# A change to a kernel

A Trainium2 kernel in Tile for eight cores. Each change is traced through the code before it is run; then its result is given, and at the end why.

## The inputs

From the reference program:

~~~python
kernel_name = 'mk_prb_d1_jaxref_r4_d312bd'
~~~

The reference program's inputs, by name, type and shape, before any split over the cores:

~~~text
L0_attn_x: bfloat16 [8, 1024, 256]
L0_attn_Wq: bfloat16 [256, 256]
L0_attn_Wk: bfloat16 [256, 256]
L0_attn_Wv: bfloat16 [256, 256]
L0_attn_Wo: bfloat16 [256, 256]
L0_ffn_col_emb: bfloat16 [16, 256]
L0_ffn_gate_w1: bfloat16 [256, 128]
L0_ffn_gate_b1: bfloat16 [128]
L0_ffn_gate_w2: bfloat16 [128, 16]
L0_ffn_gate_b2: bfloat16 [16]
L0_ffn_W_cols: bfloat16 [16, 256, 64]
L0_ffn_b_cols: bfloat16 [16, 64]
L0_ffn_proj_w: bfloat16 [1024, 256]
L0_ffn_proj_b: bfloat16 [256]
L0_ffn_ln_g: bfloat16 [256]
L0_ffn_ln_b: bfloat16 [256]
~~~

## The kernel

This version passes the check below.

~~~python
import numpy as np
import concourse.bass as bass
from concourse import mybir
from concourse.libnrt import (
    PhysicalAddress,
    get_dma_mask_from_physical,
    logical_to_physical_core_id,
)
BF = mybir.dt.bfloat16
F32 = mybir.dt.float32
F16 = mybir.dt.float16
AF = mybir.ActivationFunctionType
OP = mybir.AluOpType
AX = mybir.AxisListType
ET = mybir.EngineType
SHIFT = 40.0
SUM_LO = 1e-32
SUM_HI = 1e35
def input_shard_spec():
    return {"L0_attn_x": (("core_a", "core_b", "hbm"), None, None)}
def _rope_tables():
    inv = 1.0 / 10000.0 ** (np.arange(0, 16, 2, dtype=np.float64) / 16)
    ang = np.outer(np.arange(1024, dtype=np.float64), inv)
    full = np.concatenate([ang, ang], axis=1).T
    full = np.tile(full, (8, 1))
    return np.stack([np.cos(full), np.sin(full)], axis=1).astype(np.float16)
def _ident_rot():
    import ml_dtypes
    m = np.zeros((128, 256), np.float32)
    m[:, :128] = np.eye(128)
    for p in range(128):
        i = p % 16
        if i < 8:
            m[p + 8, 128 + p] = -1.0
        else:
            m[p - 8, 128 + p] = 1.0
    return m.astype(ml_dtypes.bfloat16)
def _masks():
    m = np.zeros((128, 10), np.float32)
    for p in range(128):
        m[p, (p // 16) % 2] = 1.0
        m[p, 2 + p // 16] = 1.0
    return m
def _steps():
    steps = []
    for g in range(2):
        for m in range(2):
            for kb in range(6):
                steps.append(("A", 2 * g + m, [(0, g, m, 1, kb, max(4, kb), 8 - max(4, kb))]))
            steps.append(("A", 2 * g + m, [(0, g, m, 1, 6, 6, 2), (256, g, m, 1, 7, 7, 1)]))
    for g in range(2):
        for m in range(2):
            steps.append(("B", 4 + g, [(0, g, m, 1, 0, 2, 2), (256, g, m, 1, 1, 2, 2)]))
            steps.append(("B", 4 + g, [(0, g, m, 1, 2, 2, 2), (256, g, m, 1, 3, 3, 1)]))
    steps.append(("D", 6, [(0, 0, 0, 2, 0, 0, 1), (256, 1, 0, 2, 0, 0, 1)]))
    for g in range(2):
        steps.append(("C", 7, [(0, g, 0, 2, 0, 1, 1), (256, g, 0, 2, 1, 1, 1)]))
    return steps
def kernel(tc, ins, outs):
    nc = tc.nc
    out = outs[0]
    I = {k[3:]: v for k, v in ins.items()}
    x = I["attn_x"]
    cs_d = nc.inline_tensor(_rope_tables())
    ir_d = nc.inline_tensor(_ident_rot())
    mk_d = nc.inline_tensor(_masks())
    with (
        tc.sbuf_pool(name="cst", bufs=1) as P1,
        tc.sbuf_pool(name="wk", bufs=3) as P2,
        tc.sbuf_pool(name="pp", bufs=8) as PP,
        tc.psum_pool(name="big", bufs=3) as PB,
        tc.psum_pool(name="av", bufs=1) as PA,
        tc.psum_pool(name="misc", bufs=1) as PM,
    ):
        def sb(shape, dt, name):
            return P1.tile(shape, dt, name=name)
        xs = sb([128, 8, 256], BF, "xs")
        xv = x[0].rearrange("(t p) d -> p t d", p=128)
        ir = sb([128, 256], BF, "ir")
        W = {n: sb([128, 2, 256], BF, n) for n in ("Wq", "Wk", "Wv", "Wo")}
        Wc = sb([128, 2, 16, 64], BF, "Wc")
        wcv = I["ffn_W_cols"][:, :, :].rearrange("c (k p) n -> k p c n", p=128)
        gw1 = sb([128, 2, 128], BF, "gw1")
        b1 = sb([128, 1], BF, "b1")
        bc8 = sb([8, 128], BF, "bc8")
        cs = sb([128, 2, 1024], F16, "cs")
        mk = sb([128, 10], F32, "mk")
        gw2 = sb([128, 16], BF, "gw2")
        ce = sb([16, 256], BF, "ce")
        gb2 = sb([128, 16], BF, "gb2")
        pw = sb([128, 8, 256], BF, "pw")
        bcs = {n: sb([128, 256], BF, n) for n in ("proj_b", "ln_g", "ln_b")}
        def kp(n):
            return I[n][:, :].rearrange("(k p) d -> p k d", p=128)
        nc.sync.dma_start(out=xs[:, 0:4, :], in_=xv[:, 0:4, :])
        nc.sync.dma_start(out=xs[:, 4:8, :], in_=xv[:, 4:8, :])
        nc.gpsimd.dma_start(out=ir[:], in_=ir_d[:, :])
        nc.sync.dma_start(out=W["Wk"][:], in_=kp("attn_Wk"))
        nc.gpsimd.dma_start(out=ce[:], in_=I["ffn_col_emb"][:, :])
        nc.gpsimd.dma_start(out=bc8[:], in_=I["ffn_b_cols"][:, :].rearrange("(j c) n -> j (c n)", c=2))
        nc.gpsimd.dma_start(out=b1[:], in_=I["ffn_gate_b1"][:].unsqueeze(1))
        nc.gpsimd.dma_start(out=mk[:], in_=mk_d[:, :])
        nc.sync.dma_start(out=W["Wq"][:], in_=kp("attn_Wq"))
        nc.sync.dma_start(out=gw1[:], in_=kp("ffn_gate_w1"))
        nc.sync.dma_start(out=Wc[:, 0], in_=wcv[0])
        nc.sync.dma_start(out=Wc[:, 1], in_=wcv[1])
        nc.sync.dma_start(out=cs[:], in_=cs_d[:, :, :])
        nc.sync.dma_start(out=W["Wv"][:], in_=kp("attn_Wv"))
        nc.sync.dma_start(out=W["Wo"][:], in_=kp("attn_Wo"))
        nc.sync.dma_start(out=gw2[:], in_=I["ffn_gate_w2"][:, :])
        nc.sync.dma_start(out=gb2[:], in_=I["ffn_gate_b2"][:].partition_broadcast(128))
        nc.sync.dma_start(out=pw[:], in_=I["ffn_proj_w"][:, :].rearrange("(j p) d -> p j d", p=128))
        for n in ("proj_b", "ln_g", "ln_b"):
            nc.sync.dma_start(out=bcs[n][:], in_=I["ffn_" + n][:].partition_broadcast(128))
        ident = ir[:, 0:128]
        eps = sb([128, 1], F32, "eps")
        nc.vector.memset(eps[:], 1e-5)
        wz = sb([128, 512], BF, "wz")
        nc.vector.memset(wz[:], 0.0)
        va = sb([128, 8, 16, 17], BF, "va")
        nc.gpsimd.memset(va[:, :, :, 16:17], 1.0)
        rank16 = sb([128, 16], F32, "rank16")
        nc.gpsimd.iota(rank16[:], pattern=[[-1, 16]], base=16, channel_multiplier=0, allow_small_or_imprecise_dtypes=True)
        st = sb([128, 8, 6], F32, "st")
        mv = sb([128, 8, 2], F32, "mv")
        rstd = sb([128, 8], F32, "rstd")
        xn = sb([128, 8, 256], BF, "xn")
        xnT = sb([128, 2, 1024], BF, "xnT")
        WT = {n: sb([128, 2, 2, 2, 128], BF, n + "T") for n in ("Wq", "Wk")}
        bcT = sb([128, 8], F32, "bcT")
        hT = sb([128, 1024], BF, "hT")
        ge = sb([128, 8, 1024], BF, "ge")
        kT = sb([128, 2, 1024], BF, "kT")
        qm = sb([128, 2, 2, 1024], BF, "qm")
        junk = sb([128, 256], F32, "junk")
        sums = sb([128, 2, 2], F32, "sums")
        msq = sb([128, 2], F32, "msq")
        nmr = sb([128, 8], F32, "nmr")
        def act_stats(t):
            i = t - 6
            nc.scalar.activation(junk[:], xs[:, t, :], AF.Square, accum_out=sums[:, 1, i:i + 1])
            nc.scalar.activation(junk[:], xs[:, t, :], AF.Identity, accum_out=sums[:, 0, i:i + 1])
        def norm(t):
            nc.vector.tensor_scalar(xn[:, t, :], xs[:, t, :], mv[:, t, 0:1], rstd[:, t:t + 1], OP.subtract, OP.mult)
        def norm_act(t):
            nc.scalar.activation(xn[:, t, :], xs[:, t, :], AF.Identity, bias=nmr[:, t:t + 1], scale=rstd[:, t:t + 1])
        def xn_tr(hf, pool, tag):
            tp = pool.tile([128, 2, 512], BF, name="tp", tag=tag)
            for t in range(4):
                for k in range(2):
                    nc.tensor.transpose(tp[:, k, t * 128:(t + 1) * 128], xn[:, 4 * hf + t, k * 128:(k + 1) * 128], ident)
            tps.append(tp)
        def xn_cp(hf):
            nc.vector.tensor_copy(out=xnT[:, :, 512 * hf:512 * hf + 512], in_=tps[hf][:])
        tps = []
        wps = {}
        def wt(n):
            ps = PB.tile([128, 2, 2, 256], F32, name="wps", tag="big")
            for ki in range(2):
                for do in range(2):
                    nc.tensor.matmul(ps[:, ki, do, :], W[n][:, do, ki * 128:(ki + 1) * 128], ir[:], start=(do == 0), stop=True, skip_group_check=True)
            wps[n] = ps
        def wt_cp(n, eng):
            dst = WT[n][:].rearrange("p a b c d -> p (a b c d)")
            src = wps[n][:].rearrange("p a b c -> p (a b c)")
            if eng is nc.scalar:
                nc.scalar.activation(dst, src, AF.Copy)
            else:
                nc.vector.tensor_copy(out=dst, in_=src)
        def half_mm(dst, w_of_k, c):
            for k in range(2):
                nc.tensor.matmul(dst, w_of_k(k), xnT[:, k, c * 512:(c + 1) * 512], start=(k == 0), stop=(k == 1))
        def rope(n, g, c0, w=512, pool=PB, tag="big"):
            pa = pool.tile([128, 2, w], F32, name="pa", tag=tag)
            cc = slice(c0, c0 + w)
            for r in range(2):
                for k in range(2):
                    first = k == 0 and (w == 512 or r == 0)
                    nc.tensor.matmul(pa[:, r, :], WT[n][:, k, g, r, :], xnT[:, k, cc], start=first, stop=True, skip_group_check=True)
            t1 = P2.tile([128, 2, w], BF, name="t1", tag="t1")
            nc.vector.tensor_tensor(t1[:], pa[:], cs[:, :, cc], OP.mult)
            if n == "Wk":
                nc.vector.tensor_tensor(kT[:, g, cc], t1[:, 0, :], t1[:, 1, :], OP.add)
            else:
                qr = P2.tile([128, w], BF, name="qr", tag="qr")
                nc.vector.tensor_tensor(qr[:], t1[:, 0, :], t1[:, 1, :], OP.add)
                for m in range(2):
                    nc.vector.tensor_scalar(qm[:, g, m, cc], qr[:], mk[:, m:m + 1], None, OP.mult)
        def rope_q(n, g, quarter):
            rope(n, g, 256 * quarter, 256, PM, "misc")
        def gelu_col(j):
            pc = PB.tile([128, 2, 512], F32, name="pc", tag="big")
            for c in range(2):
                half_mm(pc[:, c, :], lambda k: Wc[:, k, 2 * j:2 * j + 2, :].rearrange("p c n -> p (c n)"), c)
            nc.scalar.activation(ge[:, j, :], pc[:].rearrange("p a b -> p (a b)"), AF.Gelu, bias=bcT[:, j:j + 1])
        f = sb([128, 8, 256], F32, "f")
        xT = sb([128, 2, 1024], BF, "xT")
        chT = sb([128, 2, 2, 16], BF, "chT")
        L = sb([128, 8, 16], F32, "L")
        fs = sb([128, 8], F32, "fs")
        wts = sb([128, 8, 16], BF, "wts")
        wT = sb([16, 1024], BF, "wT")
        wbc = sb([128, 8, 1024], BF, "wbc")
        xpb = sb([128, 8, 256], BF, "xpb")
        xlb = sb([128, 8, 256], BF, "xlb")
        wd = nc.dram_tensor("w_bounce", [16, 1024], BF)
        VOT = sb([128, 2, 2, 256], BF, "VOT")
        sq = sb([16, 256], F32, "sq")
        ss = sb([16, 1], F32, "ss")
        rn = sb([16, 1], F32, "rn")
        c1 = sb([16, 256], F32, "c1")
        sm = sb([16, 1], F32, "sm")
        hi = sb([16, 2, 256], BF, "hi")
        fst = sb([128, 8], F32, "fst")
        def bg_v(t2, pool=PM, tag="misc"):
            pv = pool.tile([128, 2, 256], F32, name="pv", tag=tag)
            for t in range(2):
                tt = 2 * t2 + t
                for k in range(2):
                    nc.tensor.matmul(pv[:, t, :], xnT[:, k, tt * 128:(tt + 1) * 128], VOT[:, 0, k, :], start=(t == 0 and k == 0), stop=True, skip_group_check=True)
            nc.vector.tensor_copy(out=va[:, 2 * t2:2 * t2 + 2, :, 0:16], in_=pv[:].rearrange("p t (h d) -> p t h d", d=16))
        def bg_x(hf, pool=PM, tag="misc"):
            tp = pool.tile([128, 2, 512], BF, name="tp2", tag=tag)
            for t in range(4):
                for k in range(2):
                    nc.tensor.transpose(tp[:, k, t * 128:(t + 1) * 128], xs[:, 4 * hf + t, k * 128:(k + 1) * 128], ident)
            nc.vector.tensor_copy(out=xT[:, :, 512 * hf:512 * hf + 512], in_=tp[:])
        def bg_ce(pool, tag):
            tp = pool.tile([128, 2, 2, 16], BF, name="tpc", tag=tag)
            for k in range(2):
                for a in range(2):
                    nc.tensor.transpose(tp[:, k, a, :], hi[:, a, k * 128:(k + 1) * 128], ident[0:16, 0:16])
            nc.vector.tensor_copy(out=chT[:], in_=tp[:])
        def ce_prep():
            nc.vector.tensor_scalar(rn[:], rn[:], 1e-12, None, OP.max)
            nc.vector.reciprocal(out=rn[:], in_=rn[:])
            nc.vector.tensor_scalar(c1[:], ce[:], rn[:], None, OP.mult)
            nc.vector.tensor_reduce(out=sm[:], in_=c1[:], axis=AX.X, op=OP.add)
            nc.vector.tensor_scalar(sm[:], sm[:], 1.0 / 256, None, OP.mult)
            nc.vector.tensor_scalar(c1[:], c1[:], sm[:], None, OP.subtract)
            nc.vector.tensor_copy(out=hi[:, 0, :], in_=c1[:])
            nc.vector.tensor_tensor(hi[:, 1, :], c1[:], hi[:, 0, :], OP.subtract)
            nc.vector.tensor_tensor(fst[:], fst[:], rstd[:], OP.mult)
            nc.vector.tensor_scalar(fst[:], fst[:], 1e-12, None, OP.max)
            nc.vector.reciprocal(out=fst[:], in_=fst[:])
            nc.vector.tensor_tensor(fs[:], fst[:], rstd[:], OP.mult)
        pro = tc.manual_schedule(engines={ET.PE, ET.Activation, ET.DVE})
        pro.__enter__()
        nc.scalar.preload_act_table_set("sqrt_and_others")
        wp = PB.tile([128, 2, 512], F32, name="wp", tag="big")
        for i in range(8):
            nc.tensor.matmul(wp[:, i % 2, :], wz[:, 0:128], wz[:], start=True, stop=True)
        wt("Wk")
        wt("Wq")
        for t in range(6):
            nc.vector.bn_stats(out=st[:, t, :], in_=xs[:, t, :])
            if t:
                nc.vector.bn_aggr(out=mv[:, t - 1, :], in_=st[:, t - 1, :])
        nc.vector.bn_aggr(out=mv[:, 5, :], in_=st[:, 5, :])
        act_stats(6)
        act_stats(7)
        nc.vector.tensor_scalar(mv[:, 6:8, 0], sums[:, 0, :], 1.0 / 256, None, OP.mult)
        nc.vector.tensor_tensor(msq[:], mv[:, 6:8, 0], mv[:, 6:8, 0], OP.mult)
        nc.vector.scalar_tensor_tensor(mv[:, 6:8, 1], sums[:, 1, :], 1.0 / 256, msq[:], OP.mult, OP.subtract)
        nc.scalar.activation(rstd[:], mv[:, :, 1], AF.Sqrt, bias=eps[:])
        nc.vector.reciprocal(out=rstd[:], in_=rstd[:])
        nc.vector.scalar_tensor_tensor(nmr[:, 6:8], mv[:, 6:8, 0], -1.0, rstd[:, 6:8], OP.mult, OP.mult)
        for t in range(6):
            norm(t)
        for t in range(6, 8):
            nc.gpsimd.tensor_scalar(xn[:, t, :], xs[:, t, :], rstd[:, t:t + 1], nmr[:, t:t + 1], OP.mult, OP.add)
        nc.scalar.activation(fst[:], mv[:, :, 1], AF.Sqrt, scale=256.0)
        nc.scalar.activation(junk[0:16, :], ce[:], AF.Square, accum_out=ss[:])
        nc.scalar.activation(rn[:], ss[:], AF.Sqrt)
        nc.scalar.preload_act_table_set("gelu_and_others")
        for i in range(3):
            nc.tensor.matmul(wp[:, i % 2, :], wz[:, 0:128], wz[:], start=True, stop=True)
        xn_tr(0, PM, "misc")
        xn_cp(0)
        xn_tr(1, PA, "av")
        wt_cp("Wk", nc.scalar)
        xn_cp(1)
        wt_cp("Wq", nc.scalar)
        hps = PB.tile([128, 2, 512], F32, name="hps", tag="big")
        half_mm(hps[:, 0, :], lambda k: gw1[:, k, :], 0)
        half_mm(hps[:, 1, :], lambda k: gw1[:, k, :], 1)
        pt = PM.tile([128, 8], BF, name="pt", tag="misc")
        nc.tensor.transpose(pt[:], bc8[:], ident[0:8, 0:8])
        nc.vector.tensor_copy(out=bcT[:], in_=pt[:])
        nc.scalar.activation(hT[:], hps[:].rearrange("p a b -> p (a b)"), AF.Gelu, bias=b1[:])
        gelu_col(0)
        rope("Wk", 0, 0)
        gelu_col(1)
        rope("Wq", 0, 512)
        ce_prep()
        for j in range(2, 8):
            gelu_col(j)
            if j == 7:
                vo = PM.tile([128, 2, 2, 2, 128], BF, name="vo", tag="misc")
                for a, n in enumerate(("Wv", "Wo")):
                    for ki in range(2):
                        for do in range(2):
                            nc.tensor.transpose(vo[:, a, ki, do, :], W[n][:, do, ki * 128:(ki + 1) * 128], ident)
                nc.vector.tensor_copy(out=VOT[:].rearrange("p a b c -> p (a b c)"), in_=vo[:].rearrange("p a b c d -> p (a b c d)"))
        bg_ce(PA, "av")
        bg_v(0, PA, "av")
        bg_v(1)
        pre = nc.scalar.preload_act_table_set("natural_log_exp_and_others")
        pro.__exit__(None, None, None)
        aft = tc.issue_after(pre.ins)
        aft.__enter__()
        gl = sb([128, 8, 16], F32, "gl")
        mx = sb([128, 8], F32, "mx")
        ex = sb([128, 8, 16], F32, "ex")
        eq = sb([128, 8, 16], F32, "eq")
        mr = sb([128, 8], F32, "mr")
        se = sb([128, 8], F32, "se")
        b3 = lambda a: a.unsqueeze(1).to_broadcast([128, 8, 16])
        b8 = lambda a: a.unsqueeze(2).to_broadcast([128, 8, 16])
        pgs = []
        def gate_a(part):
            if part == 0:
                pgs.append(PM.tile([128, 8, 32], F32, name="pg", tag="misc"))
            pg = pgs[0]
            first = part == 0
            for t in range(4 * part, 4 * part + 4):
                tt = slice(t * 128, (t + 1) * 128)
                nc.tensor.matmul(pg[:, t, 16:32], hT[:, tt], gw2[:], start=first, stop=True, skip_group_check=True)
                first = False
                for k in range(2):
                    for a in range(2):
                        nc.tensor.matmul(pg[:, t, 0:16], xT[:, k, tt], chT[:, k, a, :], start=False, stop=True, skip_group_check=True)
            if part == 0:
                return
            nc.vector.tensor_tensor(gl[:], pg[:, :, 16:32], b3(gb2[:]), OP.add)
            nc.vector.tensor_tensor(L[:], pg[:, :, 0:16], b8(fs[:]), OP.mult)
            nc.vector.tensor_scalar(gl[:], gl[:], -43.0, None, OP.max)
        def gate_a2():
            nc.scalar.activation(gl[:], gl[:], AF.Exp, scale=-1.0)
            nc.scalar.activation(gl[:], gl[:], AF.Ln, bias=1.0)
            nc.scalar.activation(gl[:], gl[:], AF.Exp, scale=-1.0)
        def gate_b():
            nc.vector.tensor_tensor(L[:], L[:], gl[:], OP.add)
            nc.vector.tensor_reduce(out=mx[:], in_=L[:], axis=AX.X, op=OP.max)
            nc.vector.tensor_tensor(L[:], L[:], b8(mx[:]), OP.subtract)
            nc.vector.scalar_tensor_tensor(eq[:], L[:], 0.0, b3(rank16[:]), OP.is_ge, OP.mult)
            nc.vector.tensor_reduce(out=mr[:], in_=eq[:], axis=AX.X, op=OP.max)
            nc.vector.tensor_tensor(eq[:], eq[:], b8(mr[:]), OP.is_ge)
        def gate_b2():
            nc.scalar.activation(ex[:], L[:], AF.Exp)
        def gate_c():
            nc.vector.tensor_reduce(out=se[:], in_=ex[:], axis=AX.X, op=OP.add)
            nc.vector.reciprocal(out=se[:], in_=se[:])
            nc.vector.tensor_tensor(wts[:], eq[:], b8(se[:]), OP.mult)
        def bg_w():
            tp = PM.tile([16, 1024], BF, name="tpw", tag="misc")
            for t in range(8):
                nc.tensor.transpose(tp[:, t * 128:(t + 1) * 128], wts[:, t, :], ident)
            nc.vector.tensor_copy(out=wT[:], in_=tp[:])
            nc.sync.dma_start(out=wd[:, :], in_=wT[:])
            for h in (1, 0):
                ts = slice(512 * h, 512 * h + 512)
                for c2 in range(2):
                    nc.sync.dma_start(
                        out=wbc[64 * c2:64 * c2 + 64, :, ts],
                        in_=wd[:, ts].rearrange("(j c) t -> c j t", c=2)[c2].partition_broadcast(64),
                    )
        def bg_comb(h, q):
            ts = slice(512 * h, 512 * h + 512)
            js = slice(2 * q, 2 * q + 2)
            nc.vector.tensor_tensor(ge[:, js, ts], ge[:, js, ts], wbc[:, js, ts], OP.mult)
        def bg_pre(t):
            nc.gpsimd.tensor_tensor(xpb[:, t, :], xn[:, t, :], bcs["proj_b"][:], OP.add)
            nc.gpsimd.tensor_tensor(xlb[:, t, :], xs[:, t, :], bcs["ln_b"][:], OP.add)
        pys = {}
        def bg_y(t, half):
            if half == 0:
                pys[t] = [PM.tile([128, 256], F32, name="py", tag="misc")]
            py = pys[t][0]
            for j in range(4 * half, 4 * half + 4):
                nc.tensor.matmul(py[:], ge[:, j, t * 128:(t + 1) * 128], pw[:, j, :], start=(j == 0), stop=(j == 7))
            if half == 0:
                return
            y = P2.tile([128, 256], F32, name="y", tag="y")
            nc.vector.tensor_tensor(y[:], py[:], xpb[:, t, :], OP.add)
            s6 = P2.tile([128, 6], F32, name="s6", tag="s6")
            m2 = P2.tile([128, 2], F32, name="m2", tag="m2")
            r2 = P2.tile([128, 1], F32, name="r2", tag="r2")
            nc.vector.bn_stats(out=s6[:], in_=y[:])
            nc.vector.bn_aggr(out=m2[:], in_=s6[:])
            pys[t] = (y, m2, r2)
        def bg_r(t):
            y, m2, r2 = pys[t]
            nc.scalar.activation(r2[:], m2[:, 1:2], AF.Ln, bias=eps[:])
            nc.scalar.activation(r2[:], r2[:], AF.Exp, scale=-0.5)
        def bg_z(t):
            y, m2, r2 = pys[t]
            z = P2.tile([128, 256], BF, name="z", tag="z")
            nc.vector.tensor_scalar(z[:], y[:], m2[:, 0:1], r2[:], OP.subtract, OP.mult)
            nc.vector.tensor_tensor(z[:], z[:], bcs["ln_g"][:], OP.mult)
            nc.vector.tensor_tensor(f[:, t, :], z[:], xlb[:, t, :], OP.add)
        o = sb([128, 8, 256], BF, "o")
        rsum = sb([128, 8, 16], F32, "rsum")
        sm2 = sb([128, 2], F32, "sm2")
        okb = sb([128, 1], BF, "okb")
        one = sb([128, 16], BF, "one")
        nc.vector.memset(one[:], 1.0)
        flag = sb([16, 16], F32, "flag")
        flags = sb([16, 8, 16], F32, "flags")
        bad = sb([1, 1], mybir.dt.int32, "bad")
        steps = _steps()
        BASE = {"A": (4, 4), "B": (2, 2), "C": (1, 1), "D": (0, 1)}
        avt = {}
        Ps = {}
        def do_scores(b):
            _, _, items = steps[b]
            for half in range(2):
                sc = PB.tile([128, 2, 512], F32, name="sc", tag="big")
                P = PP.tile([128, 2, 512], BF, name="P", tag="P")
                Ps[b, half] = (sc, P)
                for n, (off, g, m0, nm, kb, qb0, nqb) in enumerate(items):
                    for c in range(2):
                        i = 2 * half + c
                        pr = slice(32 * i, 32 * i + 32)
                        nc.tensor.matmul(
                            sc[:, c, off:off + 128 * nqb * nm],
                            kT[pr, g, kb * 128:(kb + 1) * 128],
                            qm[pr, g, m0:m0 + nm, qb0 * 128:(qb0 + nqb) * 128],
                            start=(n == 0), stop=True, skip_group_check=True,
                            tile_position=(32 * i, 0),
                        )
            w = max(off + 128 * nqb * nm for (off, g, m0, nm, kb, qb0, nqb) in items)
            for half in range(2):
                sc, P = Ps[b, half]
                nc.scalar.activation(P[:, :, 0:w], sc[:, :, 0:w], AF.Exp, bias=-SHIFT, scale=0.25)
                diag = [it for it in items if it[4] == it[5]]
                if len(diag) == 2 and diag[1][0] == 256 and diag[0][3] == 2:
                    diag = [(0, 0, 0, 4, 0, 0, 1)]
                for (off, g, m0, nm, kb, qb0, nqb) in diag:
                    blk = P[:, :, off:off + 128 * nm].rearrange("p b (h q) -> p b h q", h=nm)
                    nc.gpsimd.affine_select(blk, blk, pattern=[[0, 2], [0, nm], [1, 128]], compare_op=OP.is_ge, fill=0.0, base=0, channel_multiplier=-1)
        def do_av(b, half):
            name, grp, items = steps[b]
            base, nq = BASE[name]
            H = {"A": 4, "B": 8, "C": 16, "D": 16}[name]
            first = half == 0 and (b == 0 or steps[b - 1][1] != grp)
            last = half == 1 and (b == len(steps) - 1 or steps[b + 1][1] != grp)
            if first:
                pool, tag = (PM, "misc") if name == "D" else (PA, "av")
                avt[grp] = pool.tile([128, nq, H, 17], F32, name="avp", tag=tag)
            av = avt[grp]
            P = Ps[b, half][1]
            for (off, g, m0, nm, kb, qb0, nqb) in items:
                for c in range(2):
                    i = 2 * half + c
                    for mm in range(nm):
                        h = 8 * g + 2 * i + m0 + mm
                        for q in range(nqb):
                            c0 = off + 128 * (mm * nqb + q)
                            nc.tensor.matmul(
                                av[:, qb0 + q - base, i if H == 4 else h % H, :],
                                P[:, c, c0:c0 + 128],
                                va[:, kb, h, :],
                                start=first, stop=True, skip_group_check=True,
                            )
                            first = False
            if last:
                g = items[0][1]
                hs = {"A": slice(8 * g + items[0][2], 8 * g + 8, 2), "B": slice(8 * g, 8 * g + 8), "C": slice(0, 16), "D": slice(0, 16)}[name]
                rec = P2.tile([128, nq, H], F32, name="rec", tag="rec")
                rs = rsum[:, base:base + nq, hs]
                nc.vector.tensor_scalar(rs, av[:, :, :, 16], 1e-36, None, OP.max)
                nc.vector.reciprocal(out=rec[:], in_=rs)
                dst = o[:, base:base + nq, :].rearrange("p t (h d) -> p t h d", d=16)[:, :, hs, :]
                nc.vector.tensor_tensor(dst, av[:, :, :, 0:16], rec[:].unsqueeze(3).to_broadcast([128, nq, H, 16]), OP.mult)
        PIECES = {"A0": (4, 5), "A1": (6, 7), "B": (2, 3), "C": (1,), "D": (0,)}
        ovw = out[:, :, :].rearrange("r (t p) d -> p t r d", p=128)
        land = {n: sb([128, 8, len(ts), 256], BF, "land" + n) for n, ts in PIECES.items()}
        resp = {n: sb([128, len(ts), 256], BF, "res" + n) for n, ts in PIECES.items()}
        oTt = {}
        def fin1(n, pool=PM, tag="misc"):
            ts = PIECES[n]
            tp = pool.tile([128, len(ts), 2, 128], BF, name="tpo", tag=tag)
            for i, t in enumerate(ts):
                for k in range(2):
                    nc.tensor.transpose(tp[:, i, k, :], o[:, t, k * 128:(k + 1) * 128], ident)
            oTt[n] = P2.tile([128, len(ts), 2, 128], BF, name="oT", tag="oT")
            nc.vector.tensor_copy(out=oTt[n][:], in_=tp[:])
        def fin2(n, pool=PM, tag="misc"):
            ts = PIECES[n]
            po = pool.tile([128, len(ts), 256], F32, name="po", tag=tag)
            for i in range(len(ts)):
                for k in range(2):
                    nc.tensor.matmul(po[:, i, :], oTt[n][:, i, k, :], VOT[:, 1, k, :], start=(i == 0 and k == 0), stop=True, skip_group_check=True)
            nc.vector.tensor_tensor(resp[n][:], po[:], f[:, ts[0]:ts[-1] + 1, :], OP.add)
        def send(n):
            ts = PIECES[n]
            sem = cc.sems[list(PIECES).index(n)]
            for arm in tc.SwitchCoreId([ET.Pool, ET.SP]):
                rank = arm.logical % 8
                base = arm.logical - rank
                def phys(r):
                    return logical_to_physical_core_id(base + r, arm.node_id_4, trn_type="TRN2")
                def mask(r):
                    return get_dma_mask_from_physical(phys(r), phys(0))
                if rank != 0:
                    pa = PhysicalAddress.from_phys(phys(0), node_id=arm.node_id_4)
                    cc.remote_dma(
                        land[n][:, rank], resp[n][:],
                        remote_sem=sem, pid=pa.pnc, routing_id=pa.rid, dma_engine_mask=mask(rank),
                    )
                else:
                    nc.sync.dma_start(out=ovw[:, ts[0]:ts[-1] + 1, 0, :], in_=resp[n][:])
                    cc.wait_entry_barrier(synchronizes=[land[n][:]])
                    cnt = sum(bin(mask(r)).count("1") for r in range(1, 8))
                    cc.wait_inc(sem, cnt, acquire=[land[n][:]])
                    for i, t in enumerate(ts):
                        nc.sync.dma_start(out=ovw[:, t, 1:8, :], in_=land[n][:, 1:8, i, :])
        def check_sums():
            rf = rsum[:].rearrange("p a b -> p (a b)")
            nc.vector.tensor_reduce(out=sm2[:, 0:1], in_=rf, axis=AX.X, op=OP.min)
            nc.vector.tensor_reduce(out=sm2[:, 1:2], in_=rf, axis=AX.X, op=OP.max)
            nc.vector.tensor_scalar(sm2[:, 0:1], sm2[:, 0:1], SUM_LO, None, OP.is_ge)
            nc.vector.scalar_tensor_tensor(okb[:], sm2[:, 1:2], SUM_HI, sm2[:, 0:1], OP.is_le, OP.mult)
            pf = PB.tile([16, 16], F32, name="pf", tag="big")
            nc.tensor.matmul(pf[:], one[:], okb[:].to_broadcast([128, 16]), start=True, stop=True)
            nc.vector.tensor_copy(out=flag[:], in_=pf[:])
        def share_flag():
            sem = cc.sems[len(PIECES)]
            inc = cc.remote_dma_broadcast_einops(flags[:], flag[:], remote_sem=sem, repeat="R p f -> S p R f")
            cc.wait_inc(sem, inc, acquire=[flags[:]])
        def exact():
            neg = ge[:, 0, :]
            pb = ge[:, 1, :]
            pt2 = ge[:, 2, :].rearrange("p (k q) -> p k q", k=8)
            res = ge[:, 4:6, :].rearrange("p a (t d) -> p (a t) d", d=256)
            with tc.sbuf_pool(name="exact", bufs=1) as PE1:
                key = PE1.tile([128, 1024], F32, name="key")
                nc.gpsimd.iota(key[:], pattern=[[1, 1024]], base=0, channel_multiplier=-1, allow_small_or_imprecise_dtypes=True)
                thr = PE1.tile([128, 1], F32, name="thr")
                nc.vector.memset(thr[:], 0.0)
                with tc.For_i(0, 8, 1) as t:
                    nc.vector.tensor_scalar(neg, key[:], thr[:], -1e30, OP.is_gt, OP.mult)
                    nc.vector.tensor_scalar(thr[:], thr[:], 128.0, None, OP.add)
                    qx = PE1.tile([128, 2, 128], BF, name="qx")
                    nc.vector.tensor_tensor(qx[:], qm[:, :, 0, bass.ds(t * 128, 128)], qm[:, :, 1, bass.ds(t * 128, 128)], OP.add)
                    ot = PE1.tile([128, 256], BF, name="ot")
                    with tc.For_i(0, 2, 1) as g:
                        kg = PE1.tile([128, 1024], BF, name="kg")
                        nc.vector.tensor_copy(out=kg[:], in_=kT[:, bass.ds(g, 1), :].rearrange("p g k -> p (g k)"))
                        with tc.For_i(0, 8, 1) as j:
                            qe = PE1.tile([128, 128], BF, name="qe")
                            nc.vector.tensor_scalar(qe[:], qx[:, bass.ds(g, 1), :].rearrange("p g q -> p (g q)"), mk[:, bass.ds(j + 2, 1)], None, OP.mult)
                            ve = PE1.tile([128, 8, 17], BF, name="ve")
                            nc.vector.tensor_copy(out=ve[:], in_=va[:, :, bass.ds(g * 8 + j, 1), :].rearrange("p k h d -> p k (h d)"))
                            sc = PB.tile([128, 1024], F32, name="xsc", tag="big")
                            for c in range(2):
                                nc.tensor.matmul(sc[:, 512 * c:512 * c + 512], qe[:], kg[:, 512 * c:512 * c + 512], start=True, stop=True)
                            sm = PE1.tile([128, 1024], F32, name="sm")
                            nc.vector.tensor_tensor(sm[:], sc[:], neg, OP.add)
                            m = PE1.tile([128, 1], F32, name="m")
                            nc.vector.tensor_reduce(out=m[:], in_=sm[:], axis=AX.X, op=OP.max)
                            nc.vector.tensor_scalar(m[:], m[:], -0.25, None, OP.mult)
                            nc.scalar.activation(pb, sm[:], AF.Exp, bias=m[:], scale=0.25)
                            tp = PM.tile([128, 8, 128], BF, name="xtp", tag="misc")
                            for kb in range(8):
                                nc.tensor.transpose(tp[:, kb, :], pb[:, 128 * kb:128 * kb + 128], ident)
                            nc.vector.tensor_copy(out=pt2, in_=tp[:])
                            av = PA.tile([128, 17], F32, name="xav", tag="av")
                            for kb in range(8):
                                nc.tensor.matmul(av[:], pt2[:, kb, :], ve[:, kb, :], start=(kb == 0), stop=(kb == 7))
                            nc.vector.reciprocal(out=m[:], in_=av[:, 16:17])
                            nc.vector.tensor_scalar(ot[:, bass.ds(g * 128 + j * 16, 16)], av[:, 0:16], m[:], None, OP.mult)
                    tp2 = PM.tile([128, 2, 128], BF, name="xto", tag="misc")
                    for k in range(2):
                        nc.tensor.transpose(tp2[:, k, :], ot[:, k * 128:(k + 1) * 128], ident)
                    oT2 = PE1.tile([128, 2, 128], BF, name="oT2")
                    nc.vector.tensor_copy(out=oT2[:], in_=tp2[:])
                    po = PA.tile([128, 256], F32, name="xpo", tag="av")
                    for k in range(2):
                        nc.tensor.matmul(po[:], oT2[:, k, :], VOT[:, 1, k, :], start=(k == 0), stop=(k == 1))
                    nc.vector.tensor_tensor(res[:, bass.ds(t, 1), :].rearrange("p t d -> p (t d)"), po[:], f[:, bass.ds(t, 1), :].rearrange("p t d -> p (t d)"), OP.add)
            with tc.collective(replica_groups=[list(range(8))], shared_outs=[land[n][:] for n in PIECES], sems=len(PIECES)) as c2:
                for n, sem in zip(PIECES, c2.sems):
                    ts = PIECES[n]
                    inc = c2.remote_dma_broadcast_einops(
                        land[n][:].rearrange("p r t d -> p r (t d)"), res[:, ts[0]:ts[-1] + 1, :].rearrange("p t d -> p (t d)"),
                        remote_sem=sem, repeat="R p f -> S p R f",
                    )
                    c2.wait_inc(sem, inc, acquire=[land[n][:]])
                    for i, t in enumerate(ts):
                        nc.sync.dma_start(out=ovw[:, t], in_=land[n][:, :, i, :])
        slots = {}
        def at(b, fn, *args):
            slots.setdefault(b, []).append((fn, args))
        at(0, bg_x, 0, PA, "av")
        at(0, rope_q, "Wk", 0, 2)
        at(1, rope_q, "Wk", 0, 3)
        at(2, bg_v, 2)
        at(3, bg_v, 3)
        at(4, bg_x, 1)
        at(5, gate_a, 0)
        at(6, gate_a, 1)
        at(7, gate_a2)
        at(8, rope_q, "Wk", 1, 0)
        at(8, gate_b)
        at(9, rope_q, "Wk", 1, 1)
        at(9, gate_b2)
        at(10, rope_q, "Wq", 1, 2)
        at(10, gate_c)
        at(12, bg_w)
        at(11, rope_q, "Wq", 1, 3)
        at(13, rope_q, "Wk", 1, 2)
        at(15, rope_q, "Wk", 1, 3)
        for t in range(8):
            at(6 + t, bg_pre, t)
        for i in range(4):
            at(16 + i // 2, bg_comb, 1, i)
            at(20 + i, bg_comb, 0, i)
        for t, a, b in ((4, 17, 18), (5, 19, 19), (6, 21, 22), (7, 23, 23), (2, 25, 25), (3, 26, 26), (1, 27, 27), (0, 28, 29)):
            at(a, bg_y, t, 0)
            at(b, bg_y, t, 1)
            at(b + 1, bg_r, t)
            at(b + 2, bg_z, t)
        at(20, rope_q, "Wq", 0, 1)
        at(24, rope_q, "Wq", 1, 1)
        at(14, rope_q, "Wq", 0, 0)
        at(7, rope_q, "Wq", 1, 0)
        at(30, fin1, "A0")
        at(31, fin2, "A0")
        at(31, send, "A0")
        at(32, fin1, "A1")
        at(33, fin2, "A1")
        at(33, send, "A1")
        at(38, fin2, "B", PB, "big")
        at(38, send, "B")
        at(39, fin1, "D", PB, "big")
        at(40, fin2, "D", PB, "big")
        at(40, send, "D")
        at(41, fin1, "C", PB, "big")
        at(41, fin2, "C", PB, "big")
        at(41, check_sums)
        at(41, send, "C")
        at(41, share_flag)
        N = len(steps)
        pre_av = {38: [(fin1, ("B", PB, "big"))]}
        with tc.collective(replica_groups=[list(range(8))], shared_outs=[land[n][:] for n in PIECES] + [flags[:]], sems=len(PIECES) + 1) as cc, tc.manual_schedule(engines={ET.PE, ET.Activation, ET.DVE}):
            late = []
            for b in range(max(slots) + 1):
                if b < N:
                    do_scores(b)
                for fn, args in pre_av.get(b, ()):
                    fn(*args)
                ends = False
                if 0 <= b - 2 < N:
                    for h in late:
                        do_av(b - 2, h)
                    do_av(b - 2, 1)
                    ends = 1 < b < N and steps[b - 2][1] != steps[b - 1][1]
                late = [0] if ends else []
                for fn, args in slots.get(b, ()):
                    fn(*args)
                if 0 <= b - 1 < N and not ends:
                    do_av(b - 1, 0)
        aft.__exit__(None, None, None)
        allf = sb([1, 1], F32, "allf")
        nc.vector.tensor_reduce(out=allf[:], in_=flags[0:1, :, 0:1], axis=AX.XY, op=OP.min)
        nc.vector.tensor_scalar(bad[:], allf[:], 127.5, None, OP.is_lt)
        rv = nc.values_load(bad[0:1, 0:1], min_val=0, max_val=1)
        with tc.If(rv > 0):
            exact()
~~~

## The check

Each version is built for the chip and then run in the instruction-level simulator with its race detector on. The run must end, and the outputs must be finite and agree with the reference within bounds. A version can fail by a data race, a semaphore race, a deadlock, NaN or inf, wrong values, a read of memory that it has not written, or a refusal by the build. The simulator fills memory that was never written with NaN and refuses most reads of bytes that still belong to an earlier tile. Tile gives a tile its slot at its first write; tiles of one tag take their slots in the order in which the code first writes them, while other ready work may be reordered; a deadlock over slots is found when the kernel is built. The race detector takes semaphore waits and drains, with what follows from them, as order. Queue order serves between TensorE's matmuls and transposes, except in the row-tile case below; on another engine it does not order a compute instruction's write after an earlier compute instruction's read, whatever the distance. It also counts as data races, when nothing orders them, two engines on one PSUM bank and 32-partition quadrant, reads included; two matmuls from different row tiles of one tiling mode into one bank and quadrant; and two Pool instructions in which different Q7 cores both read or both write the same 16 partitions, the cores being counted from each operand's start partition. A wait on an engine's compute instruction covers its earlier compute instructions. Most reads of SBUF or PSUM bytes last written under another tensor's name are refused, padding included.

## Change 1, to the kernel above

~~~diff
--- before.py
+++ after.py
@@ -54,7 +54,7 @@
             steps.append(("B", 4 + g, [(0, g, m, 1, 2, 2, 2), (256, g, m, 1, 3, 3, 1)]))
     steps.append(("D", 6, [(0, 0, 0, 2, 0, 0, 1), (256, 1, 0, 2, 0, 0, 1)]))
     for g in range(2):
-        steps.append(("C", 7, [(0, g, 0, 2, 0, 1, 1), (256, g, 0, 2, 1, 1, 1)]))
+        steps.append(("C", 7 + g, [(0, g, 0, 2, 0, 1, 1), (256, g, 0, 2, 1, 1, 1)]))
     return steps
 def kernel(tc, ins, outs):
     nc = tc.nc
@@ -442,11 +442,11 @@
         def do_av(b, half):
             name, grp, items = steps[b]
             base, nq = BASE[name]
-            H = {"A": 4, "B": 8, "C": 16, "D": 16}[name]
+            H = {"A": 4, "B": 8, "C": 8, "D": 16}[name]
             first = half == 0 and (b == 0 or steps[b - 1][1] != grp)
             last = half == 1 and (b == len(steps) - 1 or steps[b + 1][1] != grp)
             if first:
-                pool, tag = (PM, "misc") if name == "D" else (PA, "av")
+                pool, tag = (PM, "misc") if name == "D" else (PB, "big") if grp == 8 else (PA, "av")
                 avt[grp] = pool.tile([128, nq, H, 17], F32, name="avp", tag=tag)
             av = avt[grp]
             P = Ps[b, half][1]
@@ -466,7 +466,7 @@
                             first = False
             if last:
                 g = items[0][1]
-                hs = {"A": slice(8 * g + items[0][2], 8 * g + 8, 2), "B": slice(8 * g, 8 * g + 8), "C": slice(0, 16), "D": slice(0, 16)}[name]
+                hs = {"A": slice(8 * g + items[0][2], 8 * g + 8, 2), "B": slice(8 * g, 8 * g + 8), "C": slice(8 * g, 8 * g + 8), "D": slice(0, 16)}[name]
                 rec = P2.tile([128, nq, H], F32, name="rec", tag="rec")
                 rs = rsum[:, base:base + nq, hs]
                 nc.vector.tensor_scalar(rs, av[:, :, :, 16], 1e-36, None, OP.max)
@@ -478,14 +478,19 @@
         land = {n: sb([128, 8, len(ts), 256], BF, "land" + n) for n, ts in PIECES.items()}
         resp = {n: sb([128, len(ts), 256], BF, "res" + n) for n, ts in PIECES.items()}
         oTt = {}
-        def fin1(n, pool=PM, tag="misc"):
+        def fin1(n, pool=PM, tag="misc", ks=(0, 1)):
             ts = PIECES[n]
-            tp = pool.tile([128, len(ts), 2, 128], BF, name="tpo", tag=tag)
+            if n not in oTt:
+                oTt[n] = P2.tile([128, len(ts), 2, 128], BF, name="oT", tag="oT")
+            tp = pool.tile([128, len(ts), len(ks), 128], BF, name="tpo", tag=tag)
             for i, t in enumerate(ts):
-                for k in range(2):
-                    nc.tensor.transpose(tp[:, i, k, :], o[:, t, k * 128:(k + 1) * 128], ident)
-            oTt[n] = P2.tile([128, len(ts), 2, 128], BF, name="oT", tag="oT")
-            nc.vector.tensor_copy(out=oTt[n][:], in_=tp[:])
+                for k in ks:
+                    nc.tensor.transpose(tp[:, i, k - ks[0], :], o[:, t, k * 128:(k + 1) * 128], ident)
+            nc.vector.tensor_copy(out=oTt[n][:, :, ks[0]:ks[-1] + 1, :], in_=tp[:])
+        def warm(n):
+            wp = PM.tile([128, 512], F32, name="wp2", tag="misc")
+            for _ in range(n):
+                nc.tensor.matmul(wp[:], wz[:, 0:128], wz[:], start=True, stop=True)
         def fin2(n, pool=PM, tag="misc"):
             ts = PIECES[n]
             po = pool.tile([128, len(ts), 256], F32, name="po", tag=tag)
@@ -599,6 +604,7 @@
         at(2, bg_v, 2)
         at(3, bg_v, 3)
         at(4, bg_x, 1)
+        at(5, warm, 2)
         at(5, gate_a, 0)
         at(6, gate_a, 1)
         at(7, gate_a2)
@@ -614,54 +620,63 @@
         at(15, rope_q, "Wk", 1, 3)
         for t in range(8):
             at(6 + t, bg_pre, t)
+        at(7, rope_q, "Wq", 1, 0)
+        at(14, rope_q, "Wq", 0, 0)
+        at(16, rope_q, "Wq", 0, 1)
+        at(17, rope_q, "Wq", 1, 1)
         for i in range(4):
-            at(16 + i // 2, bg_comb, 1, i)
+            at(17 + i // 2, bg_comb, 1, i)
             at(20 + i, bg_comb, 0, i)
-        for t, a, b in ((4, 17, 18), (5, 19, 19), (6, 21, 22), (7, 23, 23), (2, 25, 25), (3, 26, 26), (1, 27, 27), (0, 28, 29)):
+        for t, a, b in ((4, 18, 19), (5, 20, 20), (6, 21, 22), (7, 23, 23), (2, 24, 24), (3, 25, 25), (1, 26, 26), (0, 27, 28)):
             at(a, bg_y, t, 0)
             at(b, bg_y, t, 1)
             at(b + 1, bg_r, t)
             at(b + 2, bg_z, t)
-        at(20, rope_q, "Wq", 0, 1)
-        at(24, rope_q, "Wq", 1, 1)
-        at(14, rope_q, "Wq", 0, 0)
-        at(7, rope_q, "Wq", 1, 0)
+        at(29, warm, 2)
         at(30, fin1, "A0")
+        at(30, warm, 1)
         at(31, fin2, "A0")
         at(31, send, "A0")
         at(32, fin1, "A1")
+        at(32, warm, 1)
         at(33, fin2, "A1")
         at(33, send, "A1")
-        at(38, fin2, "B", PB, "big")
-        at(38, send, "B")
-        at(39, fin1, "D", PB, "big")
-        at(40, fin2, "D", PB, "big")
-        at(40, send, "D")
-        at(41, fin1, "C", PB, "big")
-        at(41, fin2, "C", PB, "big")
-        at(41, check_sums)
-        at(41, send, "C")
-        at(41, share_flag)
+        for b in range(34, 38):
+            at(b, warm, 2)
         N = len(steps)
-        pre_av = {38: [(fin1, ("B", PB, "big"))]}
         with tc.collective(replica_groups=[list(range(8))], shared_outs=[land[n][:] for n in PIECES] + [flags[:]], sems=len(PIECES) + 1) as cc, tc.manual_schedule(engines={ET.PE, ET.Activation, ET.DVE}):
             late = []
-            for b in range(max(slots) + 1):
-                if b < N:
-                    do_scores(b)
-                for fn, args in pre_av.get(b, ()):
-                    fn(*args)
+            for b in range(N - 1):
+                do_scores(b)
                 ends = False
-                if 0 <= b - 2 < N:
+                if b >= 2:
                     for h in late:
                         do_av(b - 2, h)
                     do_av(b - 2, 1)
-                    ends = 1 < b < N and steps[b - 2][1] != steps[b - 1][1]
-                late = [0] if ends else []
+                    ends = steps[b - 2][1] != steps[b - 1][1]
+                late = [0] if ends and b < N - 2 else []
                 for fn, args in slots.get(b, ()):
                     fn(*args)
-                if 0 <= b - 1 < N and not ends:
+                if b >= 1 and not late:
                     do_av(b - 1, 0)
+            do_scores(N - 1)
+            fin1("B", PB, "big")
+            do_av(N - 3, 1)
+            fin2("B", PB, "big")
+            send("B")
+            do_av(N - 2, 0)
+            fin1("D", PB, "big")
+            do_av(N - 2, 1)
+            fin2("D", PB, "big")
+            send("D")
+            do_av(N - 1, 0)
+            fin1("C", PM, "misc", (0,))
+            do_av(N - 1, 1)
+            fin1("C", PA, "av", (1,))
+            fin2("C", PB, "big")
+            check_sums()
+            send("C")
+            share_flag()
         aft.__exit__(None, None, None)
         allf = sb([1, 1], F32, "allf")
         nc.vector.tensor_reduce(out=allf[:], in_=flags[0:1, :, 0:1], axis=AX.XY, op=OP.min)
~~~

### Trace

1. The hunks, in order.
   - `_steps`: the second C step gets group 8 instead of 7.
   - `do_av`: H for C becomes 8, group 8's `avp` moves to tag "big", and C's `hs` becomes `slice(8*g, 8*g+8)`. Touches `av`, `rec`, `rsum`, `o`.
   - `fin1`: takes `ks`, allocates `oT` once per piece, copies a part of it.
   - `warm`: new matmuls from `wz` into a one-bank tile of tag "misc", never read.
   - Slots: `warm` at 5, 29, 30, 32 and 34 to 37. Four `rope_q` calls are relisted, two of them now at 16 and 17. `bg_comb` for half 1 moves to 17 and 18, and the `bg_y` triples move.
   - Loop: runs to `range(N - 1)`, with the tail written out by hand. `pre_av` and slots 38 to 41 go.

2. Step count. A gives 2·2·7 = 28 steps (0 to 27), B gives 8 (28 to 35), D is 36, C is 37 and 38, so N = 39. The loop covers b = 0..37. The largest slot key is now 37, so no slot entry is dropped.

3. Is every `do_av` half issued once, and in order?
   - b=0 issues none. b=1 issues (0,0). b=2 issues (0,1),(1,0).
   - Middle, b=33: (31,1) runs, groups 4 and 5 differ, `late=[0]`. b=34 then runs (32,0),(32,1) and (33,0).
   - b=36: (34,1),(35,0). b=37: (35,1); `ends` is true, but `b < N - 2` is 37 < 37, false, so `late=[]` and (36,0) runs.
   - Tail: (36,1),(37,0),(37,1),(38,0),(38,1). All 78 halves appear once, each after its `do_scores`.

4. C's indices. For step 37, h = 2i+mm runs over 0..7; for step 38 it is 8..15, and `h % 8` is 0..7. The tile is [128,1,8,17] and `qb0 + q - base` = 0. `first` holds at (37,0) because group 6 ≠ 7, and at (38,0) because 7 ≠ 8. `last` holds at (37,1) because `steps[38][1]` is 8. `hs` is 0:8, then 8:16, so `rec`, `rs`, `av[:, :, :, 16]` and the 4-D `dst` all have 8 heads. The nested conditional yields PM for D, PB for group 8 and PA otherwise, as a tuple each time. Shapes agree.

5. Does group 8's accumulation share a zero region? Its 8·17·4 = 544 bytes lie in the first bank of a two-bank "big" slot, which is its own until evacuation. The Trainium skill's PSUM page says a first matmul clears the written bits of the whole bank on the quadrants it writes, and later matmuls without the flag add where the bit is set. One `start` at (38,0) is followed only by that tile's own matmuls, so the sums hold.

6. Slots of "big" (three of two banks). First writes at the end: two `sc` of step 37, two of 38, `tpo` B, `po` B, `tpo` D, `po` D, `avp` 8, `po` C, `pf`. Each `sc` is freed by an Exp that `do_scores` issues itself, and each `tpo` or `po` by a DVE instruction in its own helper. `avp` 8 stays open from (38,0) to (38,1); between them stands only `fin1("C", PM, "misc", (0,))`, which takes no big slot. No cycle.

7. Slots of "misc" (one).
   - b=5: `warm` comes before `gate_a(0)`, and `pg` closes in slot 6, with nothing of this tag between.
   - `py` of t=4 is open from 18 to 19, t=6 from 21 to 22, t=0 from 27 to 28. Slot 22 runs `bg_comb`, `bg_z`, then the second half; slot 28 runs `bg_z(1)`, then the second half. The Wq ropes sit at 16 and 17, before t=4 opens.
   - b=37: `warm` precedes D's `avp`, which closes in (36,1); between stand scores and `fin1("B", PB, "big")`. `fin1` C comes later.
   Could an unread warm tile hold its slot for ever? Release follows all accessors, here only matmuls, so it ends with them.

8. Slot of "av". Group 5 is evacuated at b=37, group 7 opens at (37,0) and closes at (37,1), with only `fin1("D", PB, "big")` between. `fin1("C", PA, "av", (1,))` follows. Closed.

9. `warm` operands: lhsT [128,128], rhs [128,512], output 512 fp32 = 2048 bytes, exactly one bank. `wz` is zeroed by the early memset and written nowhere else. Its neighbours in misc during the loop are full-row matmuls and transposes; the row-tiled scores go to "big" banks. No row tiles meet in one bank here.

10. Split `fin1`. For ks=(0,), `tp` is [128,1,1,128] and the destination is `oT[:, :, 0:1, :]`; for (1,) the index `k - ks[0]` is 0 and the destination is `1:2`. Does the first half read unwritten `o`? It reads `o[:,1,0:128]`, heads 0..7, written by (37,1). The second reads columns 128:256 after (38,1). `fin2` C reads `oT` after both copies. B reads `o[:,2:4]`, finished at (35,1), and D reads `o[:,0]` after (36,1). The oT tag has three buffers for B, D and C, and earlier ones are read by then.

11. Moved gate work. `bg_comb(1, 0..1)` at 17 covers j 0..3, used by y(4,0) at 18; q 2 and 3 at 18 come before y(4,1) at 19. Half 0 finishes at 23, before y(2) at 24. y(5) to y(7) need half 1 only.
   - `y` buffers: at 24, 25 and 26 the `bg_z` of the tile two slots back was listed earlier, so at most three are live, which equals `bufs=3`.
   - `f[:,0]` is ready at 30; A0 reads `f[:,4:6]` at 31; D reads tile 0 in the tail.

12. `qm` quarters. B needs quarter 1 from b=28, written at 16 and 17. D and C need quarter 0, written at 14 and 7. All earlier than use.

13. Sends keep the order A0, A1, B, D, C with semaphore indices taken from PIECES. `do_scores(38)` and its `affine_select` stand before `send("B")`. `check_sums` reads `rsum` after (38,1) filled heads 8:16, and the flag share follows. Dropping `pre_av` removes no data wait, since Tile tracks these tiles.

14. Weighing. No fault remains from the steps above. The riskiest new access is group 8's `avp` in the "big" rotation while `fin1` C's first half reads `o`; it closes on `fin1("C", PM, "misc", (0,))` taking another tag, and on `hs` giving that half to group 7. The forecast is a pass.

Verdict before the run: it passes the check (chance of passing: 88 in 100).

### Result

The version passed the check.

## Why change 1 passed

A near version deadlocked:

~~~text
concourse.bass_interp.DeadlockException: Deadlock detected!
Tile wp2_624 (needed by I-625, InstMatmult from kernel.py::493) is waiting for a slot of tag 'misc' of pool 'misc' (bufs=1); all of that tag's slots are held by pg_603.
If the tiles on a line above must be live at the same time, raise bufs= for their tag or give some of them another tag.
Core 0, ins I-626, InstMatmult from kernel.py::460 deadlocked waiting for instruction I-625, InstMatmult from kernel.py::493 to start in instruction I-626
Core 0, ins I-627, InstMatmult from kernel.py::460 deadlocked waiting for instruction I-626, InstMatmult from kernel.py::460 to start in instruction I-627
[cut]
~~~

From that version to this one:

~~~diff
--- before.py
+++ after.py
@@ -605,4 +605,5 @@
         at(3, bg_v, 3)
         at(4, bg_x, 1)
+        at(5, warm, 2)
         at(5, gate_a, 0)
         at(6, gate_a, 1)
@@ -620,6 +621,6 @@
         for t in range(8):
             at(6 + t, bg_pre, t)
-        at(5, warm, 1)
-        at(6, warm, 1)
+        at(7, rope_q, "Wq", 1, 0)
+        at(14, rope_q, "Wq", 0, 0)
         at(16, rope_q, "Wq", 0, 1)
         at(17, rope_q, "Wq", 1, 1)
~~~

Tag "misc" has one slot, and `gate_a` keeps it across two steps: part 0 creates `pg` through `pgs.append(PM.tile(...))` and returns early. Only part 1 issues the `nc.vector.tensor_tensor` reads of `pg`. The deciding rule, from the message and the check's slot rule, is that under a manual schedule a tile of a one-slot tag, first written while another still has accesses to come that need matmuls behind it in the same order, waits for a slot that the queue behind it must free.

In the near version `at(5, warm, 1)` stands after `at(5, gate_a, 0)`, and `at(6, warm, 1)` after `at(6, gate_a, 1)`. Slots run in listing order, so the warm of step 5 is first written while `pg` is open. The message says this: `wp2_624` waits for a slot of tag 'misc' held by `pg_603`, and I-626 waits for I-625 on the manually scheduled TensorE order. Line 460 is the matmul of `do_av`, so I-626 and I-627 are attention matmuls queued behind the warm one. The part 1 matmuls, which the reads that release `pg` need, stand further back in the same order.

Here `at(5, warm, 2)` precedes `at(5, gate_a, 0)`. The warm tile's only accesses are its matmuls, so it is released before `pg` is first written, and no other "misc" tile is created until part 1 has read `pg`: step 6 adds only `bg_pre`, on Pool with SBUF tiles. The two `rope_q` lines that the diff also adds run at steps 7 and 14, after part 1, and play no part in this deadlock.

On a chip. No chip run of this version is shown, and a pass in the simulator leaves that open.

The trace in hindsight. The forecast was right. Step 7 decided it: `warm` comes before `gate_a(0)` and nothing of tag "misc" falls between the two parts, which is exactly where the near version deadlocked. Its doubt whether an unread warm tile could hold its slot for ever is settled by the clean build. Recounted: 39 steps, 78 halves, last slot key 37, 544 bytes for group 8's tile, 2048 for the warm tile; all agree. Step 13's remark that dropping `pre_av` removes no wait also holds, since `fin1("B", PB, "big")` is reissued in the tail after `do_scores(N - 1)`. No step rested on left-out lines.

To carry over. When filler work is added on a one-slot PSUM tag under a manual schedule, find every tile of that tag kept open across steps, such as `pg` between the two `gate_a` parts, and check by listing order that no new tile of the tag is first written inside that span.
